# A change to a kernel

A Trainium2 kernel in raw Bass. Each change is traced through the code before it is run; then its result is given, and at the end why.

## The inputs

From the reference program:

~~~python
kernel_name = 'mk_xattn_seq_d4_seqx_r8_0d7540'
~~~

The reference program's inputs, by name, type and shape:

~~~text
x: float32 [8, 128, 128]
ctx_1024: float32 [8, 128, 128]
mask_BxS2_ff1: float32 [8, 128]
L0_xattn_wq: float32 [128, 128]
L0_xattn_wk: float32 [128, 128]
L0_xattn_wv: float32 [128, 128]
L0_xattn_wo: float32 [128, 128]
L0_xattn_bo: float32 [128]
L0_xattn_ln_gamma: float32 [128]
L0_xattn_ln_beta: float32 [128]
L1_xattn_wq: float32 [128, 1024]
L1_xattn_wk: float32 [128, 1024]
L1_xattn_wv: float32 [128, 1024]
L1_xattn_wo: float32 [1024, 128]
L1_xattn_norm_w: float32 [128]
L2_xattn_qkv_w: float32 [384, 128]
L2_xattn_sa_out_w: float32 [128, 128]
L2_xattn_sa_out_b: float32 [128]
L2_xattn_r_w1: float32 [128, 128]
L2_xattn_r_b1: float32 [128]
L2_xattn_r_w2: float32 [1, 128]
L2_xattn_r_b2: float32 [1]
L2_xattn_ca_in_w: float32 [384, 128]
L2_xattn_ca_in_b: float32 [384]
L2_xattn_ca_out_w: float32 [128, 128]
L2_xattn_ca_out_b: float32 [128]
L2_xattn_ff_w1: float32 [512, 128]
L2_xattn_ff_b1: float32 [512]
L2_xattn_ff_w2: float32 [128, 512]
L2_xattn_ff_b2: float32 [128]
L2_xattn_n1_g: float32 [128]
L2_xattn_n1_b: float32 [128]
L2_xattn_n2_g: float32 [128]
L2_xattn_n2_b: float32 [128]
L2_xattn_n3_g: float32 [128]
L2_xattn_n3_b: float32 [128]
L3_xattn_Wq: float32 [16, 128, 8]
L3_xattn_bq: float32 [16, 8]
L3_xattn_Wk: float32 [16, 128, 8]
L3_xattn_bk: float32 [16, 8]
L3_xattn_Wv: float32 [16, 128, 8]
L3_xattn_bv: float32 [16, 8]
L3_xattn_Wo: float32 [128, 128]
L3_xattn_bo: float32 [128]
L3_xattn_gamma: float32 [128]
L3_xattn_beta: float32 [128]
~~~

## The kernel

This version passes the check below. Parts that the changes do not touch are left out, as marked.

~~~python
from contextlib import ExitStack
import numpy as np
import concourse.bass as bass
from concourse import mybir
P = 128
B = 8
T = B * P
HALF = T // 2
PAIR = 2 * P
H = 16
E = 8
HD = 64
NT = H * HD // P
FF = 512
BLOCK = 64
G = 32
TWO = 96
ROW_SUM = E
N_ITEM = 4 * B
HOLE = 3 * B
HOLES = 1
F32 = mybir.dt.float32
BF16 = mybir.dt.bfloat16
ACT = mybir.ActivationFunctionType
ALU = mybir.AluOpType
AX = mybir.AxisListType
PAD = -1e10
NEG = -float(2 ** 30)
CAUSAL = -1e30
TWO_ONES = float(np.array([0x3F803F80], np.uint32).view(np.float32)[0])
SLOTS = {"q": (0, 0, 0, 1, 1, 2), "k": (0, 1, 2, 0, 1, 0)}
ROW_SLOT = 6
HALVES = ((0, 4), (4, 4))
PAIRS = ((0, 2), (2, 2), (4, 2), (6, 2))
MATS = ["k0", "q0", "v0", "o0", "v1", "a1", "q2", "k2", "v2", "o2", "qc", "kc", "vc", "oc", "q3", "k3",
        "v3", "o3", "r1", "o1", "f1", "f2"]
WIDTH = {"a1": 2 * H * HD, "v1": H * HD, "o1": H * HD, "f1": FF, "f2": FF}
MAT_AT = {}
# ... lines 39 to 42 left out
N_MAT = _at
COLS = ["norm_w", "n1_g", "n1_b", "n2_g", "n2_b", "n3_g", "n3_b", "bq_c", "bk_c", "bq_3", "bk_3",
        "r_b1", "r_w2", "r_b2", "f_b0", "f_b1", "f_b2", "f_b3"]
BIAS_AT = COLS.index("bq_c")
ROWS = ["bo_0", "g_0", "b_0", "bo_2", "bv_c", "bo_c", "b_ff", "bv_3", "bo_3", "g_3", "b_3"]
def build(nc, xt_d, x_d, ctxt_d, mask_d, wmat_d, wcol_d, wrow_d, out_d):
    ctx = ExitStack()
    with ctx:
        def sb(name, shape, dt=F32):
            return ctx.enter_context(nc.sbuf_tensor(name, shape, dt))
        sems = {}
        def sem(name):
            if name not in sems:
                sems[name] = ctx.enter_context(nc.semaphore(name))
            return sems[name]
# ... lines 58 to 61 left out
        r2p = sb("r2p", [P, P])
        wrow = sb("wrow", [P, len(ROWS) * P])
        x = sb("x", [P, B, P])
        resid = sb("resid", [P, B, P])
# ... lines 66 to 72 left out
        qs = sb("qs", [P, 8, T], BF16)
        ks0 = sb("ks0", [P, 8, T], BF16)
        ks1 = sb("ks1", [P, 8, T], BF16)
        qk_even = sb("qk_even", [P, 2, NT, PAIR])
        v1all = sb("v1all", [P, B, H * HD])
        probs = sb("probs", [P, 4, T])
        vall = sb("vall", [P, B, P])
        vpad = sb("vpad", [P, 2, 8, TWO])
        osum = sb("osum", [P, 2, PAIR])
        onorm = sb("onorm", [P, 2, P])
        onT = sb("onT", [P, 2, P])
# ... lines 84 to 98 left out
        sel = sb("sel", [P, 2, 4, P], BF16)
        kaug = sb("kaug", [P, T], BF16)
        mrows = sb("mrows", [B, P])
        mu = sb("mu", [P, 4, B])
        identF = sb("identF", [P, P])
        identB = sb("identB", [P, P], BF16)
        causal = sb("causal", [P, P], BF16)
        masks = sb("masks", [P, 2, 2, P], BF16)
        psum = ctx.enter_context(nc.psum_tensor("psum", [P, 8, 512], F32))
        group = osum[:, 0, 0:BLOCK]
        ks = (ks0, ks1)
        parts = {"q": part_q, "k": part_k}
        def wide_f32(stack, i):
            return stack[:, 2 * i:2 * i + 2, :].rearrange("p c t -> p (c t)").bitcast(F32)
        maskbc = xn[:, :, :].rearrange("p b t -> p (b t)")
        ones = resid[:, 0:4, :].rearrange("p b t -> p (b t)")
        zeros = resid[:, 4:8, :].rearrange("p b t -> p (b t)")
        up = probs[:, 2, 0:HALF].bitcast(BF16).rearrange("p (b c) -> p b c", c=P)
        def bank(n, k=1):
            return psum[:, n, :] if k == 1 else psum[:, n:n + k, :].rearrange("p a n -> p (a n)")
        def mat(name):
            return wmat[:, MAT_AT[name][0]:MAT_AT[name][1]]
        def col(name):
            i = COLS.index(name)
            return wcol[:, i:i + 1]
        def row(name, n=1):
            i = ROWS.index(name)
            return wrow[:, i * P:(i + 1) * P].unsqueeze(1).broadcast_to([P, n, P])
        def tok(ap):
            return ap.rearrange("p (b t) -> p b t", t=P)
        def rg(j):
            return slice(G * j, G * j + G)
        def bt(b):
            return slice(b * P, b * P + P)
        class Layer:
            def __init__(self, n, at, w, scale, vall, k_in, v_in, bv=None, bias=None):
                self.n, self.at, self.scale, self.vall, self.bv = n, at, scale, vall, bv
                self.q, self.k, self.v, self.o = ("q" + w, "k" + w, "v" + w, "o" + w)
                self.k_in, self.v_in = k_in, v_in
                self.slot = at % 2
                self.bq = bcol[:, bias:bias + 1] if bias is not None else None
                self.bk = bcol[:, bias + 1:bias + 2] if bias is not None else None
            MM = {"q": (PAIRS[:2] + HALVES[1:], HALVES[:1] + PAIRS[2:], PAIRS, PAIRS),
                  "k": (PAIRS[:2] + HALVES[1:], HALVES[:1] + PAIRS[2:], HALVES, HALVES)}
            CUT = {"q": (PAIRS[:2] + HALVES[1:], PAIRS, PAIRS, PAIRS),
                   "k": (PAIRS[:2] + HALVES[1:], PAIRS, HALVES, HALVES)}
            def mm_done(self, what, b0):
                name = what[0]
                n = sum(len(u) for u in self.MM[name][:self.at])
                return sem(what), n + 1 + max(i for i, u in enumerate(self.MM[name][self.at]) if u[0] <= b0)
            def cut_done(self, what, b0):
                name = what[0]
                n = sum(len(u) for u in self.CUT[name][:self.at])
                return sem(what), n + 1 + [u[0] for u in self.CUT[name][self.at]].index(b0)
            def stacked(self, name, b):
                starts = [u[0] for u in self.CUT[name][self.at]]
                if b not in starts:
                    return []
                layers = sum(any(u[0] == b for u in c) for c in self.CUT[name][:self.at + 1])
                return [(sem(f"{name}s{b}"), 16 * len(SLOTS[name]) * layers)]
            def v_done(self, what, g):
                return sem(what), 2 * self.at + g + 1
        L0 = Layer("L0", 0, "0", 1.0, vall, ctxT, ctxT)
        L2 = Layer("L2", 1, "2", P ** -0.5, vall, xnT, xnT)
        LC = Layer("LC", 2, "c", E ** -0.5, tok(mat("v1")), ctxT, ctxT, "bv_c", 0)
        L3 = Layer("L3", 3, "3", E ** -0.5, vall, ctxT, ctxT, "bv_3", 2)
        LAYERS = (L0, L2, LC, L3)
        def layer(n):
            return LAYERS[n // B]
        def at(s, lo, hi):
            n = s if s < HOLE else s - HOLES
            return n if lo <= n < hi and not HOLE <= s < HOLE + HOLES else None
        def before(s):
            return min(s, HOLE) - 1 if s < HOLE + HOLES else s - HOLES - 1
        def probs_of(n, half):
            return probs[:, 2 * (n % 2) + half, :]
        def o_bank(n):
            return bank(6 + n % 2)
        def m_turned(n):
            return bank(3)[:, 0:P // 2].bitcast(BF16)
        def data_of_S(n):
            L, b = layer(n), n % B
            ready = L.stacked("q", b) + L.stacked("k", b)
            if n == 0:
                ready += [(sem("kaug_in"), 16), (sem("slots0"), 48)]
            if n == 2:
                ready += [(sem("slots2"), 48)]
            return ready
        FREED = {(0, 1): [L0.v_done("v_out", 1)],
                 (10, 1): [(sem("xnT_T2"), 3)],
                 (11, 0): [L2.mm_done("k_rest", 6), L2.mm_done("q_rest", 6)],
                 (11, 1): [L2.v_done("v_out", 1)],
                 (13, 0): [LC.mm_done("k_rest", 0)], (13, 1): [LC.v_done("v_out", 0)],
                 (14, 0): [LC.mm_done("k_rest", 4)], (16, 0): [LC.v_done("v_out", 1)],
                 (17, 1): [L3.v_done("v_out", 0)], (18, 0): [L3.mm_done("k_rest", 0)],
                 (19, 1): [L3.v_done("v_out", 1)], (20, 0): [L3.mm_done("k_rest", 4)]}
        def freed(n, half, what, count):
            FREED.setdefault((n, half), []).append((what, count))
        V1_EVEN = {1: (0,), 2: (3,), 3: (6,), 4: (9,), 5: (12,), 6: (15,)}
        V1_ODD = {1: (1, 2), 2: (4, 5), 3: (7, 8), 4: (10, 11), 5: (13, 14)}
        for _n in range(B):
            if _n in V1_EVEN:
                freed(_n, 1, sem("v_out_L1"), V1_EVEN[_n][-1] + 1)
            if _n in V1_ODD:
                freed(_n + 1, 0, sem("v_out_L1"), V1_ODD[_n][-1] + 1)
        freed(7, 0, sem("a_out"), 2)
        freed(7, 1, sem("a_out"), 3)
        for _p in range(4):
            freed(14 + 2 * _p, 1, sem("xnT_TC"), _p + 1)
            freed(15 + 2 * _p, 0, *LC.mm_done("q_rest", 2 * _p))
        def item_of(s):
            return s if s < HOLE else max(HOLE, s - HOLES)
# ... lines 211 to 217 left out
        def S_ready(e, n, half):
            if half == 0:
                for what, count in data_of_S(n):
                    e.wait_ge(what, count)
            if n == B:
                e.wait_ge(L1("exp_done"), 2 * B - 1 + half)
            elif n > 0:
                e.wait_ge(sem("max_done"), 2 * n + half - 1)
            if half and n not in (0, B):
                e.wait_ge(sem("mT_read"), n)
            for what, count in FREED.get((n, half), []):
                e.wait_ge(what, count)
        def T_ready(e, n, half):
            if n == 0 and half == 0:
                e.wait_ge(sem("maskbc"), 3)
                e.wait_ge(*L0.mm_done("q_rest", 2))
            if 2 * n + half:
                e.wait_ge(sem("exp_done"), 2 * n + half)
        def heads(half):
            return [(c, r, slice(HD * r, HD * r + HD), 2 * c + half) for c in range(4) for r in range(2)]
        def pe_mask(e, at, turned, stop):
            for c in range(2):
                for r in range(2):
                    rows = slice(BLOCK * r, BLOCK * r + BLOCK)
                    out = bank(at + r).rearrange("p (h c t) -> p h c t", h=4, c=2)[:, :, c, :]
                    mm = e.matmul(out, masks[rows, turned, c, :],
                                  identB[rows, rows].unsqueeze(1).broadcast_to([BLOCK, 4, BLOCK]),
                                  start=False, stop=stop, skip_group_check=True)
            return mm
        def pe_masks(e, to):
            for c in range(2):
                cols = slice(BLOCK * c, BLOCK * c + BLOCK)
                for r in range(2):
                    rows = slice(BLOCK * r, BLOCK * r + BLOCK)
                    e.matmul(bank(to)[rows, bt(c)], causal[:, cols], identB[:, :], start=True, stop=True)
                    mm = e.matmul(bank(to)[rows, bt(2 + c)], identB[:, cols], causal[:, :], start=True, stop=True)
            mm.then_inc(sem("masks_mm"), 1)
        def pe_scores(e, n, half, m, mhalf):
            if m is not None:
                M, b = layer(m), m % B
                T_ready(e, m, mhalf)
                for c, r, rows, i in heads(mhalf):
                    e.matmul(bank(4 + r)[:, bt(c)], ks[M.slot][rows, i, bt(b)], qs[rows, i, bt(b)],
                             start=(c == 0), stop=False, skip_group_check=True)
                if M is L2:
                    pe_mask(e, 4, 1, False)
                e.wait_ge(sem("mT_read"), m + 1)
                for i in range(4):
                    for a in range(2):
                        rows = slice(HD * a, HD * a + HD)
                        mm = e.matmul(bank(4 + a)[:, bt(i)], sel[rows, mhalf, i, :], mrow[rows, m % 2, :],
                                      start=False, stop=True, skip_group_check=True)
                mm.then_inc(sem("T_mm"), 1)
            if n is not None:
                L, b = layer(n), n % B
                S_ready(e, n, half)
                for c, r, rows, i in heads(half):
                    s_mm = e.matmul(bank(2 * half + r)[:, bt(c)], qs[rows, i, bt(b)], ks[L.slot][rows, i, bt(b)],
                                    start=(c == 0), stop=L is not L2, skip_group_check=True)
                if L is L2:
                    s_mm = pe_mask(e, 2 * half, 0, True)
                s_mm.then_inc(sem("S_mm"), 1)
        def pe_mT(e, n):
            e.wait_ge(sem("split_done"), n + 1)
            e.transpose(m_turned(n), mp[:, n % 2, :], identB[:, :]).then_inc(sem("mT_mm"), 1)
        def pe_V(e, n):
            e.wait_ge(sem("exp_done"), 2 * n + 2)
# ... lines 285 to 295 left out
            for half in range(2):
                for a in range(2):
                    for c in range(4):
                        pt = probs_of(n, half)[:, bt(2 * c + a)]
                        mm = e.matmul(o_bank(n)[rg(c), bt(half)], vpad[:, n % 2, 4 * half + c, G * a:G * a + G], pt,
                                      start=(a == 0), stop=(a == 1), skip_group_check=True)
            mm.then_inc(sem("V_mm"), 1)
        def pe_back(e, n):
            e.wait_ge(sem("osum"), n + 1)
            for half in range(2):
                mm = e.transpose(o_bank(n)[:, bt(2 + half)], osum[:, n % 2, bt(half)], identF[:, :])
            mm.then_inc(sem("back_mm"), 1)
        def pe_onT(e, n):
            e.wait_ge(sem("onorm"), n + 1)
            e.transpose(o_bank(n)[:, 0:P], onorm[:, n % 2, :], identF[:, :]).then_inc(sem("onT_mm"), 1)
        def pe_z(e, n):
            e.wait_ge(sem("onT"), n + 1)
            e.matmul(o_bank(n)[:, P:2 * P], onT[:, n % 2, :], mat(layer(n).o),
                     start=True, stop=True).then_inc(sem("z_mm"), 1)
# ... lines 315 to 333 left out
        def act_mrow(e, n):
            e.wait_ge(sem("mT_mm"), n + 1)
            if n >= 2:
                e.wait_ge(sem("T_mm"), 2 * n - 2)
            e.copy(mrow[:, n % 2, :], m_turned(n)).then_inc(sem("mT_read"), 1)
        def act_exp(e, n, half):
            e.wait_ge(sem("T_mm"), 2 * n + half + 1)
            if n >= 2:
                e.wait_ge(sem("V_mm"), n - 1)
            e.activation(probs_of(n, half), bank(4, 2), ACT.Exp, scale=layer(n).scale)\
             .then_inc(sem("exp_done"), 1)
        def act_osum(e, n):
            e.wait_ge(sem("V_mm"), n + 1)
            if n >= 2:
                e.wait_ge(sem("back_mm"), n - 1)
            e.copy(osum[:, n % 2, :], o_bank(n)[:, 0:PAIR]).then_inc(sem("osum"), 1)
        def act_onT(e, n):
            e.wait_ge(sem("onT_mm"), n + 1)
            if n >= 2:
                e.wait_ge(sem("z_mm"), n - 1)
            e.copy(onT[:, n % 2, :], o_bank(n)[:, 0:P]).then_inc(sem("onT"), 1)
# ... lines 355 to 371 left out
        def pool_v(e, n):
            L, b = layer(n), n % B
            e.wait_ge(*L.v_done("v_out", b // 4))
            if n >= 2:
                e.wait_ge(sem("V_mm"), n - 1)
            e.tensor_copy(
                vpad[:, n % 2, :, :].rearrange("p g (a c) -> p g a c", a=2)[:, :, :, 0:E],
                L.vall[:, b, :].rearrange("p (g a d) -> p g a d", a=2, d=E)).then_inc(sem("vpad_in"), 1)
# ... lines 380 to 393 left out
        def pool_attn(e, steps, lo, hi, extra, behind=lambda s: None):
            for s in steps:
                n, n1 = at(s, lo, hi), at(s - 1, lo, hi)
                if n1 is not None:
                    pool_v(e, n1)
                extra(s)
                if n is not None:
                    pool_split(e, n)
                behind(s)
        def dve_max(e, n, half):
            e.wait_ge(sem("S_mm"), 2 * n + half + 1)
            if n >= 2 and half == 0:
                e.wait_ge(sem("split_done"), n - 1)
            e.tensor_reduce(maxs[:, n % 2, 8 * half:8 * half + 8],
                            bank(2 * half, 2).rearrange("p (h k) -> p h k", k=P), AX.X, ALU.max, negate=True)\
             .then_inc(sem("max_done"), 1)
        def dve_norm(e, n):
            o = o_bank(n)[:, PAIR:2 * PAIR].rearrange("p (h r) -> p h r", h=H)
            e.wait_ge(sem("back_mm"), n + 1)
            e.reciprocal(rsum[:, n % 2, :], o[:, :, ROW_SUM]).then_inc(sem("rsum"), 1)
            e.wait_ge(sem("rsum"), n + 1)
            if n >= 2:
                e.wait_ge(sem("onT_mm"), n - 1)
            e.tensor_tensor(onorm[:, n % 2, :].rearrange("p (h d) -> p h d", h=H), o[:, :, 0:E],
                            rsum[:, n % 2, :].unsqueeze(2).broadcast_to([P, H, E]), ALU.mult)\
             .then_inc(sem("onorm"), 1)
        def dve_z(e, n):
            L, b = layer(n), n % B
            e.wait_ge(sem("z_mm"), n + 1)
            e.wait_ge(sem(f"resid_{L.n}"), b // 4 + 1 if L in (L0, L2) else b // 2 + 1)
            e.tensor_tensor(x[:, b, :], o_bank(n)[:, P:2 * P], resid[:, b, :], ALU.add)\
             .then_inc(sem("z_read"), 1)
            dve_stats(e, L.n, b, sem("z_read"), n - b)
        def dve_stats(e, n, b, ready, past=0):
            e.wait_ge(ready, past + b + 1)
            e.bn_stats(stats6[:, b, :], x[:, b, :]).then_inc(sem(f"bn_{n}"), 1)
            e.wait_ge(sem(f"bn_{n}"), b + 1)
            e.bn_aggr(stats[:, b, :], stats6[:, b, :]).then_inc(sem(f"stats_{n}"), 1)
        def dve_attn(e, steps, lo, hi, even, odd, first=lambda s: None, end_of_even=lambda s: None):
            for s in steps:
# ... lines 434 to 445 left out
                odd(s)
        def pool_resid(e, n, bias, b0, nb, ready, count):
            e.wait_ge(sem(ready), count)
            e.tensor_tensor(resid[:, b0:b0 + nb, :], x[:, b0:b0 + nb, :], row(bias, nb), ALU.add)\
             .then_inc(sem(f"resid_{n}"), 1)
# ... lines 451 to 463 left out
        def dve_msq(e, n, src, g):
            bs = slice(2 * g, 2 * g + 2)
            m = sem(f"msq_{n}")
            e.wait_ge(sem(f"stats_{src}"), 2 * g + 2)
            e.tensor_tensor(meansq[:, bs], stats[:, bs, 0], stats[:, bs, 0], ALU.mult).then_inc(m, 1)
            e.wait_ge(m, 2 * g + 1)
            e.tensor_tensor(meansq[:, bs], meansq[:, bs], stats[:, bs, 1], ALU.add).then_inc(m, 1)
        def dve_xn(e, n, kind, b0, nb, i=None):
            e.wait_ge(sem(f"rs_{n}"), 2 * (b0 // nb if i is None else i) + 2)
            for b in range(b0, b0 + nb):
                if kind == "rms":
                    e.tensor_scalar(xn[:, b, :], x[:, b, :], rstd[:, b:b + 1], None, ALU.mult)\
                     .then_inc(sem(f"xn_{n}"), 1)
                else:
                    e.tensor_scalar(xn[:, b, :], x[:, b, :], stats[:, b, 0:1], rstd[:, b:b + 1],
                                    ALU.subtract, ALU.mult).then_inc(sem(f"xn_{n}"), 1)
        def pe_turn(e, n, b0, nb, to, plain=False, c0=0):
            if plain:
                e.wait_ge(sem("ff_read"), b0 // nb + 1)
            else:
                e.wait_ge(sem(f"xn_{n}"), b0 + nb)
            for b in range(nb):
                mm = e.transpose(bank(to)[:, bt(c0 + b)], (x if plain else xn)[:, b0 + b, :], identF[:, :])
            mm.then_inc(sem(f"turn_{n}"), 1)
        def act_turn(e, n, b0, nb, to, gain=None, bias=None, i=None, c0=0):
            e.wait_ge(sem(f"turn_{n}"), (b0 // nb if i is None else i) + 1)
            e.activation(xnT[:, b0 * P:(b0 + nb) * P], bank(to)[:, c0 * P:(c0 + nb) * P], ACT.Identity,
                         scale=col(gain) if gain else 1.0, bias=col(bias) if bias else 0.0)\
             .then_inc(sem(f"xnT_{n}"), 1)
        def pe_proj(e, L, name, b0, nb, to, c0=0):
            src = xnT if name == "q" else L.k_in
            for r in range(2):
                mm = e.matmul(bank(to)[HD * r:HD * r + HD, c0:c0 + nb * P],
                              mat(L.q if name == "q" else L.k)[:, r::2],
                              src[:, b0 * P:(b0 + nb) * P], start=True, stop=True)
            mm.then_inc(sem(f"{name}_mm"), 1)
        def toks(b0, nb):
            return slice(b0 * P, (b0 + nb) * P)
        def rest_of(name, b0, nb):
            return rest_k[:, toks(b0, nb)] if name == "k" else rest_q[:, toks(b0 % 4, nb)]
        def blocks(ap, c):
            return ap.rearrange("p (b c t) -> p b c t", c=2, t=BLOCK)[:, :, c, :]
        def pe_mask_rows(e, b0, nb, to):
            for b in range(b0, b0 + nb):
                mm = e.matmul(bank(to)[:, bt(b - b0)], identF[0:B, b:b + 1].broadcast_to([B, P]), mrows[:, :],
                              start=True, stop=True)
            mm.then_inc(sem("maskbc_mm"), 1)
        def act_mask_rows(e, i, b0, nb, to):
            e.wait_ge(sem("maskbc_mm"), i)
            e.copy(maskbc[:, toks(b0, nb)], bank(to)[:, 0:nb * P]).then_inc(sem("maskbc"), 1)
        def dve_raw(e, b0, nb, to):
            e.wait_ge(*L0.mm_done("k_mm", b0))
            e.wait_ge(sem("maskbc"), b0 // 2 + 1)
            e.tensor_tensor(rest_of("k", b0, nb), bank(to)[:, 0:nb * P], maskbc[:, toks(b0, nb)], ALU.mult)\
             .then_inc(sem("k_raw"), 1)
# ... lines 519 to 563 left out
        def act_p1(e, L, name, b0, nb):
            e.wait_ge(*L.mm_done(f"{name}_rest", b0))
            e.copy(parts[name][:, 1, toks(b0, nb)], rest_of(name, b0, nb)).then_inc(sem(f"{name}_p1"), 1)
            if name == "q" and L in (LC, L3):
                stack_dma(e, L, "q", b0, nb, 1)
        def any_p2(e, L, name, b0, nb):
            e.wait_ge(*L.cut_done(f"{name}_p1", b0))
            e.tensor_tensor(parts[name][:, 2, toks(b0, nb)], rest_of(name, b0, nb), parts[name][:, 1, toks(b0, nb)],
                            ALU.subtract).then_inc(sem(f"{name}_p2"), 1)
        def stack_dma(e, L, name, b0, nb, p):
            if p == 0:
                e.wait_ge(*L.mm_done(f"{name}_p0", b0))
            else:
                e.wait_ge(*L.cut_done(f"{name}_p{p}", b0))
            to = qs if name == "q" else ks[L.slot]
            for n, part in enumerate(SLOTS[name]):
                if part == p:
                    e.dma_start(to[n::8, :, toks(b0, nb)], parts[name][:, p, toks(b0, nb)])\
                     .then_inc(sem(f"{name}s{b0}"), 16)
        def fill_slots(e, b0, nb):
            for to, slot, value in ((ks0, 7, zeros), (qs, 6, ones), (qs, 7, ones)):
                e.dma_start(to[slot::8, :, toks(b0, nb)], value.bitcast(BF16)[:, 0:nb * P])\
                 .then_inc(sem(f"slots{b0}"), 16)
        def stack_up(e, L, name, b0, nb):
            for p in (0, 2) if name == "q" and L in (LC, L3) else (0, 1, 2):
                stack_dma(e, L, name, b0, nb, p)
        def pe_v(e, L, g, to):
            for b in range(4):
                mm = e.matmul(bank(to)[:, bt(b)], L.v_in[:, bt(4 * g + b)], mat(L.v), start=True, stop=True)
            mm.then_inc(sem("v_mm"), 1)
        def act_v(e, L, g, to):
            e.wait_ge(*L.v_done("v_mm", g))
            e.copy(L.vall[:, 4 * g:4 * g + 4, :], tok(bank(to))).then_inc(sem("v_out"), 1)
        def dve_v(e, L, g, to):
            e.wait_ge(*L.v_done("v_mm", g))
            e.tensor_tensor(L.vall[:, 4 * g:4 * g + 4, :], tok(bank(to)), row(L.bv, 4), ALU.add)\
             .then_inc(sem("v_out"), 1)
        qk_of = (qk_even, ks0[:, :, :].rearrange("p c t -> p (c t)").bitcast(F32)
                 .rearrange("p (a i k) -> p a i k", a=2, k=PAIR))
        KIND = {"q": 0, "k": 1}
# ... lines 604 to 608 left out
        def pe_a1(e, g, to):
            for k in range(4):
                mm = e.transpose(bank(to)[:, bt(k)], a1[:, 4 * g + k, :], identF[:, :])
            mm.then_inc(sem("a_mm"), 1)
        def act_a1(e, g, to):
            e.wait_ge(sem("a_mm"), g + 1)
            e.copy(a1[:, 4 * g:4 * g + 4, :], tok(bank(to))).then_inc(sem("a_out"), 1)
        def pe_v1(e, c, to):
            e.matmul(bank(to), ctxT[:, bt(c // 2)], mat("v1")[:, c % 2 * 512:(c % 2 + 1) * 512],
                     start=True, stop=True).then_inc(L1("v_mm"), 1)
        def act_v1(e, c, to):
            e.wait_ge(L1("v_mm"), c + 1)
            e.copy(v1[:, c // 2, c % 2 * 512:(c % 2 + 1) * 512], bank(to)).then_inc(L1("v_out"), 1)
        def chunk_at(i, name, c):
            return 8 * i + 4 * (c // 2) + 2 * (name == "q") + c % 2
        def chunk_bank(i, name, c):
            return 7 if i else chunk_at(i, name, c) % 4
        def pe_chunk(e, i, name, c):
# ... lines 627 to 636 left out
            for t in range(2):
                mm = e.matmul(bank(chunk_bank(i, name, c))[:, t * PAIR:(t + 1) * PAIR],
                              a1[:, 2 * (2 * c + t) + KIND[name], :], src[:, i * PAIR:(i + 1) * PAIR],
                              start=True, stop=True)
            mm.then_inc(L1("c_mm"), 1)
        def act_chunk(e, i, name, c):
            e.wait_ge(L1("c_mm"), chunk_at(i, name, c) + 1)
            e.copy(qk_of[i % 2][:, KIND[name], 2 * c:2 * c + 2, :],
                   bank(chunk_bank(i, name, c)).rearrange("p (t k) -> p t k", t=2)).then_inc(L1("c_out"), 1)
        def chunks(b):
            if b // 2 + 1 >= B // 2:
                return [(), (), (), ()]
            c = 2 * (b % 2)
            return [("k", c), ("k", c + 1), ("q", c), ("q", c + 1)]
        def pe_s1(e, b, half):
            i, bb = b // 2, b % 2
            e.wait_ge(L1("c_out"), chunk_at(i, "q", 2 * half + 1) + 1 if b else 6 + 2 * half)
            if b >= 1:
                e.wait_ge(L1("exp_done"), 2 * b + half - 1)
            qk = qk_of[i % 2]
            for t in range(4):
                for pp in range(2):
                    r = slice(HD * pp, HD * pp + HD)
                    mm = e.matmul(bank(2 * half + pp)[:, bt(t)], qk[r, 0, 4 * half + t, bt(bb)],
                                  qk[r, 1, 4 * half + t, bt(bb)], start=True, stop=True)
            mm.then_inc(L1("s_mm"), 1)
        def pe_turn1(e, b, half):
            e.wait_ge(L1("norm"), 2 * b + half + 1)
            if 2 * b + half >= 1:
                e.wait_ge(L1("pT_out"), 2 * b + half)
            else:
                e.wait_ge(sem("xnT_T1"), 2)
            for s in range(8):
                mm = e.transpose(bank(4, 2)[:, bt(s)], probs[:, half, bt(s)], identF[:, :])
            mm.then_inc(L1("turn_mm"), 1)
        def pe_out1(e, b, half):
# ... lines 673 to 680 left out
            for t in range(4):
                for pp in range(2):
                    h = 8 * half + 2 * t + pp
                    mm = e.matmul(bank(6)[HD * pp:HD * pp + HD, bt(t)],
                                  v1[:, b, h * HD:(h + 1) * HD], pT[:, half, bt(4 * pp + t)],
                                  start=True, stop=True)
            mm.then_inc(L1("pv_mm"), 1)
        def pe_z1(e, b):
            e.wait_ge(L1("o_out"), 2 * b + 2)
            for t in range(NT):
                mm = e.matmul(bank(6)[:, 0:P], on1[b % 2][:, t, :], mat("o1")[:, bt(t)],
                              start=(t == 0), stop=(t == NT - 1))
            mm.then_inc(L1("z_mm"), 1)
# ... lines 694 to 725 left out
        def act_exp1(e, b, half):
            e.wait_ge(L1("max_done"), 2 * b + half + 1)
            if b >= 1:
                e.wait_ge(L1("turn_mm"), 2 * b + half - 1)
            for s in range(8):
                ins = e.activation(probs[:, half, bt(s)], bank(2 * half, 2)[:, bt(s)],
                                   ACT.Exp, bias=maxs[:, b % 2, 8 * half + s:8 * half + s + 1])
            ins.then_inc(L1("exp_done"), 1)
        def act_pT1(e, b, half):
            e.wait_ge(L1("turn_mm"), 2 * b + half + 1)
            if b >= 1:
                e.wait_ge(L1("pv_mm"), 2 * b + half - 1)
            e.copy(pT[:, half, :], bank(4, 2)).then_inc(L1("pT_out"), 1)
        def act_out1(e, b, half):
            e.wait_ge(L1("pv_mm"), 2 * b + half + 1)
            if b >= 2:
                e.wait_ge(L1("z_mm"), b - 1)
            e.copy(on1[b % 2][:, 4 * half:4 * half + 4, :], tok(bank(6))).then_inc(L1("o_out"), 1)
# ... lines 744 to 771 left out
        def dve_max1(e, b, half):
            e.wait_ge(L1("s_mm"), 2 * b + half + 1)
            if b == 0 and half == 0:
                e.wait_ge(sem("split_done"), B)
            e.tensor_reduce(maxs[:, b % 2, 8 * half:8 * half + 8],
                            bank(2 * half, 2).rearrange("p (h k) -> p h k", k=P), AX.X, ALU.max, negate=True)\
             .then_inc(L1("max_done"), 1)
        def dve_norm1(e, b, half):
            n = 2 * b + half + 1
            p8 = probs[:, half, :].rearrange("p (h k) -> p h k", k=P)
            sums = mres[:, half, 0, 0:8]
            rec = mres[:, half, 1, 0:8]
            e.wait_ge(L1("exp_done"), n)
            e.tensor_reduce(sums, p8, AX.X, ALU.add).then_inc(L1("sum"), 1)
            e.wait_ge(L1("sum"), n)
            e.reciprocal(rec, sums).then_inc(L1("rec"), 1)
            e.wait_ge(L1("rec"), n)
            e.tensor_tensor(p8, p8, rec.unsqueeze(2).broadcast_to([P, 8, P]), ALU.mult).then_inc(L1("norm"), 1)
        def dve_z1(e, b):
            e.wait_ge(L1("z_mm"), b + 1)
            e.tensor_tensor(x[:, b, :], bank(6)[:, 0:P], x[:, b, :], ALU.add).then_inc(L1("z_read"), 1)
            dve_stats(e, "L1", b, L1("z_read"))
# ... lines 794 to 813 left out
        def pe_f1(e, p):
            e.wait_ge(sem("xnT_TF"), p + 1)
            for c in range(4):
                mm = e.matmul(bank(c // 2)[:, c % 2 * PAIR:(c % 2 + 1) * PAIR], mat("f1")[:, bt(c)],
                              xnT[:, p * PAIR:(p + 1) * PAIR], start=True, stop=True)
                if c % 2:
                    mm.then_inc(sem("h_mm"), 1)
        def act_relu(e, p, c):
            e.wait_ge(sem("h_mm"), 2 * p + 1)
            e.activation(hT[:, p % 2, c, :], bank(0)[:, bt2(c)], ACT.Relu, bias=col(f"f_b{c}"))\
             .then_inc(sem("h_act"), 1)
        def dve_relu(e, p, c):
            e.wait_ge(sem("h_mm"), 2 * p + 2)
            e.tensor_scalar(hT[:, p % 2, c, :], bank(1)[:, bt2(c)], col(f"f_b{c}"), 0.0, ALU.add, ALU.max)\
             .then_inc(sem("h_dve"), 1)
        def bt2(c):
            return slice(c % 2 * PAIR, (c % 2 + 1) * PAIR)
        def pe_f2(e, p):
            e.wait_ge(sem("h_act"), 2 * p + 2)
            e.wait_ge(sem("h_dve"), 2 * p + 2)
            for b in range(2):
                for c in range(4):
                    mm = e.matmul(bank(2)[:, bt(b)], hT[:, p % 2, c, bt(b)], mat("f2")[:, bt(c)],
                                  start=(c == 0), stop=(c == 3))
            mm.then_inc(sem("f2_mm"), 1)
        def dve_ff(e, p):
            e.wait_ge(sem("f2_mm"), p + 1)
            e.wait_ge(sem("resid_FF"), p + 1)
            bs = slice(2 * p, 2 * p + 2)
            e.tensor_tensor(x[:, bs, :], tok(bank(2)[:, 0:PAIR]), resid[:, bs, :], ALU.add).then_inc(sem("ff_read"), 1)
        def free(e, s, odd):
            n = before(s + 1) if odd else before(s)
            e.wait_ge(sem("max_done"), 2 * n + 1 if odd else 2 * n + 2)
        block = ctx.enter_context(nc.Block())
        @block.sync
        def _(e):
            c0, c1, c2, c3 = MAT_AT["v0"][0], MAT_AT["v1"][0], MAT_AT["a1"][0], MAT_AT["q2"][0]
            e.dma_start(wmat[:, 0:c0], wmat_d[:, 0:c0]).then_inc(sem("in_w0"), 16)
            e.dma_start(ctxT[:, 0:PAIR], ctxt_d[:, 0:PAIR]).then_inc(sem("in_ctx0"), 16)
            e.dma_start(ctxT[:, PAIR:T], ctxt_d[:, PAIR:T]).then_inc(sem("in_ctx1"), 16)
            e.dma_start(xnT[:, PAIR:T], xt_d[:, PAIR:T]).then_inc(sem("in_xT1"), 16)
            e.wait_ge(sem("fill"), 2)
            fill_slots(e, 0, 2)
            e.dma_start(wmat[:, c0:c1], wmat_d[:, c0:c1]).then_inc(sem("in_v0"), 16)
            stack_up(e, L0, "k", 0, 2)
            stack_dma(e, L0, "q", 0, 2, 2)
            e.wait_ge(sem("kaug_out"), 1)
            e.dma_start(ks0[ROW_SLOT::8, :, :], kaug[:, :]).then_inc(sem("kaug_in"), 16)
            fill_slots(e, 2, 6)
            for p in range(3):
                stack_dma(e, L0, "k", 2, 2, p)
                stack_dma(e, L0, "q", 2, 2, p)
            e.dma_start(x[:, :, :], x_d).then_inc(sem("in_x"), 16)
            e.dma_start(wrow[:, :], wrow_d.partition_broadcast(P)).then_inc(sem("in_rows"), 16)
            stack_up(e, L0, "k", 4, 4)
            stack_up(e, L0, "q", 4, 4)
            e.dma_start(wcol[:, :], wcol_d).then_inc(sem("in_cols"), 16)
            e.dma_start(wmat[:, c2:c3], wmat_d[:, c2:c3]).then_inc(sem("in_a1"), 16)
            e.dma_start(wmat[:, c3:N_MAT], wmat_d[:, c3:N_MAT]).then_inc(sem("in_w2"), 16)
            r0 = MAT_AT["r1"][0]
            for r in range(2):
                rows = slice(HD * r, HD * r + HD)
                e.dma_start(bcol[rows, :], wcol_d[r::2, BIAS_AT:BIAS_AT + 4]).then_inc(sem("in_bias"), 16)
                e.dma_start(r1p[rows, :], wmat_d[r::2, r0:r0 + P]).then_inc(sem("in_r1"), 16)
            e.wait_ge(sem("ks1_zero"), 1)
            for b0, nb in PAIRS[:2]:
                stack_up(e, L2, "k", b0, nb)
            for b0, nb in PAIRS[:2]:
                stack_up(e, L2, "q", b0, nb)
            for b0, nb in PAIRS[2:]:
                stack_up(e, L2, "k", b0, nb)
                stack_up(e, L2, "q", b0, nb)
            e.wait_ge(sem("ks0_zero"), 4)
            stack_up(e, LC, "k", 0, 4)
            stack_up(e, LC, "k", 4, 4)
# ... lines 889 to 901 left out
        def _(e):
            p = sem("pre")
            e.memset(identF[:, :], 0.0).then_inc(p, 1)
            e.memset(identB[:, :], 0.0).then_inc(p, 1)
            e.wait_ge(p, 2)
            e.affine_select(out=identF[:, :], in_=identF[:, :], compare_op=ALU.not_equal, fill=1.0,
                            base=0, pattern=[[-1, P]], channel_multiplier=1).then_inc(sem("identF"), 1)
            e.affine_select(out=identB[:, :], in_=identB[:, :], compare_op=ALU.not_equal, fill=1.0,
                            base=0, pattern=[[-1, P]], channel_multiplier=1).then_inc(sem("identB"), 1)
            e.wait_ge(sem("up"), 3)
            e.memset(mp[:, :, :], 0.0).then_inc(p, 1)
            e.memset(vpad[:, :, :, :], 0.0).then_inc(p, 1)
            e.memset(small[:, 0:1], -0.5).then_inc(p, 1)
            e.memset(causal[:, :], 0.0).then_inc(p, 1)
            e.wait_ge(p, 6)
            e.memset(vpad[:, :, :, :].rearrange("p w g (a c) -> p (w g) a c", a=2)[:, :, :, ROW_SUM:ROW_SUM + 1], 1.0)\
             .then_inc(sem("vpad_one"), 1)
            def extra0(s):
                if s == 0:
                    e.affine_select(out=causal[:, :], in_=causal[:, :], compare_op=ALU.is_ge, fill=CAUSAL,
                                    base=0, pattern=[[-1, P]], channel_multiplier=1).then_inc(sem("causal"), 1)
                if s == 3:
                    e.wait_ge(sem("in_rows"), 16)
                    e.wait_ge(sem("slots0"), 48)
                    e.wait_ge(sem("slots2"), 48)
                    for g in range(2):
                        pool_resid(e, "L0", "bo_0", 4 * g, 4, "in_x", 16)
                if s in (3, 4, 5, 6):
                    e.memset(wide_f32(ks1, s - 3), 0.0)
                if s == 7:
                    e.memset(small[:, 1:2], 1.0).then_inc(sem("ks1_zero"), 1)
                if 5 <= s <= 11 and s % 2:
                    pool_rstd(e, "N0", "L0", "ln", 1e-5, s - 5, 2)
                if 6 <= s <= 12 and s % 2 == 0:
                    pool_rstd(e, "T1", "X1", "rms", 1e-6, s - 6, 2)
            pool_attn(e, range(0, 13), 0, B, extra0)
            pool_rstd(e, "T2", "L1", "ln", 1e-5, 0, 4, 0)
            any_p2(e, L2, "k", 0, 2)
            any_p2(e, L2, "k", 2, 2)
            m = sem("masks")
            e.wait_ge(sem("keep"), 1)
            e.wait_ge(sem("causal"), 1)
            e.wait_ge(sem("ks1_zero"), 1)
            one = small[:, 1:2].broadcast_to([P, 2])
            mine = kmine[:, 0:1].broadcast_to([P, 2])
            e.wait_ge(sem("kmine"), 2)
# ... lines 948 to 959 left out
            def extra2(s):
# ... lines 961 to 966 left out
                if s in (8, 9, 10, 11):
                    e.wait_ge(L1("s_mm"), 2 * B)
                    e.memset(wide_f32(ks0, s - 8), 0.0).then_inc(sem("ks0_zero"), 1)
                if 13 <= s <= 19 and s % 2:
                    pool_rstd(e, "TC", "L2", "ln", 1e-5, s - 13, 2)
# ... lines 972 to 982 left out
                    pool_rstd(e, "N3", "L3", "ln", 1e-5, s - 30, 2)
            def behind2(s):
                if s in (9, 11):
                    any_p2(e, L2, "k", s - 5, 2)
                    any_p2(e, L2, "q", s - 5, 2)
                if s in (13, 14):
                    any_p2(e, LC, "k", 4 * (s - 13), 4)
                if s in (18, 20):
                    any_p2(e, L3, "k", 2 * (s - 18), 4)
            pool_attn(e, range(8, 37), B, N_ITEM, extra2, behind2)
        @block.tensor
        def _(e):
            e.wait_ge(sem("identF"), 1)
            e.wait_ge(sem("in_mrows"), 16)
            e.transpose(bank(2)[:, 0:B], mrows[:, :], identF[0:B, 0:B]).then_inc(sem("mask_mm"), 1)
            pe_mask_rows(e, 0, 2, 4)
            e.wait_ge(sem("in_w0"), 16)
            e.wait_ge(sem("in_ctx0"), 16)
            pe_proj(e, L0, "k", 0, 2, 0)
            e.wait_ge(sem("in_xT0"), 16)
            pe_proj(e, L0, "q", 0, 2, 1)
            pe_mask_rows(e, 2, 2, 6)
            e.wait_ge(sem("identB"), 1)
            e.wait_ge(sem("up"), 3)
            kb = bank(3).bitcast(BF16)
            for b in range(B):
                mm = e.transpose(kb[:, bt(b)], up[:, b, :], identB[:, :])
            mm.then_inc(sem("kaug_mm"), 1)
            e.wait_ge(sem("in_ctx1"), 16)
            e.wait_ge(sem("maskbc"), 1)
            pe_proj(e, L0, "k", 2, 2, 4)
            e.wait_ge(sem("in_xT1"), 16)
            pe_proj(e, L0, "q", 2, 2, 5)
            e.wait_ge(sem("in_v0"), 16)
            pe_v(e, L0, 0, 2)
            e.wait_ge(sem("kaug_out"), 1)
            pe_v(e, L0, 1, 3)
            e.wait_ge(sem("sel"), 1)
            e.wait_ge(sem("vpad_one"), 1)
            def even0(s):
                if s == 1:
                    e.wait_ge(sem("in_v1"), 16)
                for c in V1_EVEN.get(s, ()):
                    free(e, s, 0)
                    pe_v1(e, c, 2)
                if s == 7:
                    free(e, s, 0)
                    pe_a1(e, 2, 2)
                if s == 8:
                    free(e, 7, 1)
                    e.wait_ge(sem("a_out"), 4)
                    e.wait_ge(sem("xnT_T1"), 1)
                    pe_chunk(e, 0, "k", 0)
                    pe_chunk(e, 0, "k", 1)
                if s == 9:
                    e.wait_ge(L1("c_out"), 2)
                    pe_chunk(e, 0, "k", 2)
                    pe_chunk(e, 0, "k", 3)
            def odd0(s):
                if s == 0:
                    pe_proj(e, L0, "q", 4, 4, 7)
                    e.wait_ge(sem("k_raw"), 2)
                    pe_mask_rows(e, 4, 4, 4)
                    e.wait_ge(sem("maskbc"), 2)
                    pe_proj(e, L0, "k", 4, 4, 6)
# ... lines 1048 to 1168 left out
            def ahead2(s):
                if 22 <= s <= 28 and s % 2 == 0:
                    free(e, s, 0)
                    pe_turn(e, "TF", s - 22, 2, 3, c0=2)
# ... lines 1173 to 1178 left out
            pe_proj(e, L2, "k", 4, 2, 7)
            pe_proj(e, L2, "q", 4, 2, 7, PAIR)
            pe_attn(e, range(10, 37), B, N_ITEM, even2, odd2, ahead2)
        @block.scalar
        def _(e):
            e.dma_start(mrows[:, :], mask_d.rearrange("(b t) -> b t", t=P)).then_inc(sem("in_mrows"), 16)
            e.dma_start(xnT[:, 0:PAIR], xt_d[:, 0:PAIR]).then_inc(sem("in_xT0"), 16)
            e.wait_ge(sem("identF"), 1)
            e.copy(small[:, 2:3], identF[:, 0:1]).then_inc(sem("warm"), 1)
# ... lines 1188 to 1201 left out
            act_p1(e, L0, "k", 2, 2)
            act_p1(e, L0, "q", 2, 2)
            act_p0(e, L0, "q", 4, 4, 7)
            act_mask_rows(e, 3, 4, 4, 4)
            def even0(s):
                if s == 1:
                    act_p0(e, L0, "k", 4, 4)
                for c in V1_EVEN.get(s, ()):
                    act_v1(e, c, 2)
                if s == 7:
                    act_a1(e, 2, 2)
                if s == 8:
                    act_chunk(e, 0, "k", 0)
                    act_chunk(e, 0, "k", 1)
                if s == 9:
                    act_chunk(e, 0, "k", 2)
                    act_chunk(e, 0, "k", 3)
            def odd0(s):
                if s == 1:
                    act_p1(e, L0, "q", 4, 4)
                    act_p1(e, L0, "k", 4, 4)
                for i, c in enumerate(V1_ODD.get(s, ())):
                    act_v1(e, c, i)
                if s == 6:
                    act_a1(e, 0, 0)
                    act_a1(e, 1, 1)
                if s == 7:
                    act_a1(e, 3, 0)
                    e.wait_ge(sem("in_cols"), 16)
                    act_turn(e, "T1", 0, 2, 1, "norm_w")
                if s == 8:
                    act_chunk(e, 0, "q", 0)
                    act_chunk(e, 0, "q", 1)
                if s == 9:
                    act_chunk(e, 0, "q", 2)
                    act_chunk(e, 0, "q", 3)
                    act_exp1(e, 0, 0)
            act_attn(e, range(0, 10), 0, B, even0, odd0)
            act_osum(e, B - 1)
            act_exp1(e, 0, 1)
            act_turn(e, "T1", 2, 2, 4, "norm_w")
            act_onT(e, B - 1)
            def during1(b, place):
# ... lines 1245 to 1290 left out
            def odd2(s):
                if s == 9:
                    e.wait_ge(*L2.mm_done("q_mm", 4))
                    act_p0(e, L2, "k", 4, 2, 7)
                    act_p0(e, L2, "q", 4, 2, 7, PAIR)
                if s == 10:
                    act_p0(e, L2, "k", 6, 2, 0)
# ... lines 1298 to 1309 left out
            def first2(s, half):
                if half == 0 and 15 <= s <= 21 and s % 2:
                    act_p1(e, LC, "q", s - 15, 2)
                if half and 24 <= s <= 30 and s % 2 == 0:
                    act_p1(e, L3, "q", s - 24, 2)
            act_attn(e, range(9, 37), B, N_ITEM, even2, odd2, first2)
        @block.vector
        def _(e):
            e.memset(up[:, :, :], 0.0).then_inc(sem("up"), 1)
            e.memset(ones, TWO_ONES).then_inc(sem("fill"), 1)
            e.memset(zeros, 0.0).then_inc(sem("fill"), 1)
            u = sem("mask_split")
            e.wait_ge(sem("mask_mm"), 1)
            e.tensor_scalar(mu[:, 0, :], bank(2)[:, 0:B], -1.0, -PAD, ALU.add, ALU.mult).then_inc(u, 1)
            e.wait_ge(u, 1)
            e.wait_ge(sem("up"), 1)
            part = [up[:, :, :].rearrange("p b (r x) -> p b r x", r=2)[:, :, :, 8 * k:8 * k + 8] for k in range(3)]
            def wide(k):
                return mu[:, k, :].unsqueeze(2).unsqueeze(3).broadcast_to([P, B, 2, 8])
            e.tensor_copy(part[0], wide(0)).then_inc(u, 1)
            e.wait_ge(u, 2)
            e.tensor_tensor(mu[:, 1, :], mu[:, 0, :], part[0][:, :, 0, 0], ALU.subtract).then_inc(u, 1)
            e.wait_ge(u, 3)
            e.tensor_copy(part[1], wide(1)).then_inc(sem("up"), 1)
            e.wait_ge(sem("up"), 2)
            e.tensor_tensor(mu[:, 2, :], mu[:, 1, :], part[1][:, :, 0, 0], ALU.subtract).then_inc(u, 1)
            e.wait_ge(u, 4)
            e.tensor_copy(part[2], wide(2)).then_inc(sem("up"), 1)
            dve_raw(e, 0, 2, 0)
            dve_rest(e, L0, "k", 0, 2)
            dve_rest(e, L0, "q", 0, 2, 1)
            any_p2(e, L0, "k", 0, 2)
            any_p2(e, L0, "q", 0, 2)
            e.wait_ge(sem("kaug_mm"), 1)
            e.tensor_copy(kaug[:, :], bank(3).bitcast(BF16)).then_inc(sem("kaug_out"), 1)
            dve_raw(e, 2, 2, 4)
            c = sem("picked")
            e.wait_ge(sem("identF"), 1)
            e.tensor_reduce(group, identF[:, :].rearrange("p (a c) -> p c a", c=BLOCK), AX.X, ALU.add)\
             .then_inc(c, 1)
            e.wait_ge(c, 1)
            for h in range(2):
                e.tensor_reduce(pick[:, 4 * h:4 * h + 4],
                                group[:, G * h:G * h + 12].rearrange("p (k i) -> p i k", i=4), AX.X, ALU.add)\
                 .then_inc(c, 1)
            e.wait_ge(c, 3)
            e.tensor_copy(sel[:, :, :, :].rearrange("p h i t -> p (h i) t"),
                          pick[:, :].unsqueeze(2).broadcast_to([P, 8, P])).then_inc(sem("sel"), 1)
            dve_rest(e, L0, "k", 2, 2)
            dve_rest(e, L0, "q", 2, 2, 5)
            def norm0(p):
                e.wait_ge(sem("rs_N0"), 2 * p + 2)
                for b in (2 * p, 2 * p + 1):
                    e.scalar_tensor_tensor(out=xn[:, b, :], in0=x[:, b, :], scalar=stats[:, b, 0:1],
                                           in1=row("g_0")[:, 0, :], op0=ALU.subtract, op1=ALU.mult)\
                     .then_inc(sem("scaled"), 1)
                for b in (2 * p, 2 * p + 1):
                    e.wait_ge(sem("scaled"), b + 1)
# ... lines 1368 to 1373 left out
            def even0(s):
                if s == 1:
                    dve_rest(e, L0, "k", 4, 4)
                if s == 2:
                    any_p2(e, L0, "k", 4, 4)
                    any_p2(e, L0, "q", 4, 4)
                if s in (6, 8):
                    dve_xn(e, "T1", "rms", s - 6, 2)
            def odd0(s):
                if s == 0:
                    any_p2(e, L0, "k", 2, 2)
                    any_p2(e, L0, "q", 2, 2)
                    dve_raw(e, 4, 4, 6)
                    dve_rest(e, L0, "q", 4, 4, 7)
                if s in (5, 7):
                    norm0((s - 5) // 2)
                if s == 9:
                    dve_max1(e, 0, 0)
# ... lines 1392 to 1425 left out
            def even2(s):
                if s == 9:
                    dve_z1(e, B - 1)
                if s == 13:
                    dve_v(e, LC, 0, 2)
                if s in (17, 19):
                    dve_v(e, L3, (s - 17) // 2, 2)
                if 23 <= s <= 29 and s % 2:
                    dve_ff(e, (s - 23) // 2)
            def output(b0):
                bs, n = slice(b0, b0 + 2), b0 // 2
                dve_xn(e, "N3", "ln", b0, 2)
                e.wait_ge(sem("xn_N3"), b0 + 2)
                e.tensor_tensor(xn[:, bs, :], xn[:, bs, :], row("g_3", 2), ALU.mult).then_inc(sem("aff3"), 1)
                e.wait_ge(sem("aff3"), n + 1)
                e.tensor_tensor(xn[:, bs, :], xn[:, bs, :], row("b_3", 2), ALU.add).then_inc(sem("out_ready"), 1)
            def odd2(s):
                if s == 9:
                    e.wait_ge(*L2.mm_done("q_p0", 4))
                    dve_rest(e, L2, "k", 4, 2, 7)
                    dve_rest(e, L2, "q", 4, 2, 7, PAIR)
                    dve_xn(e, "T2", "ln", 6, 2, 2)
                if 13 <= s <= 19 and s % 2:
# ... lines 1449 to 1465 left out
            def late(s):
                if 21 <= s <= 27 and s % 2:
                    dve_xn(e, "TF", "ln", s - 21, 2)
            def first2(s):
                if 15 <= s <= 21 and s % 2:
                    any_p2(e, LC, "q", s - 15, 2)
            def end_of_even(s):
                if 24 <= s <= 30 and s % 2 == 0:
                    dve_rest(e, L3, "q", s - 24, 2, 2)
                    any_p2(e, L3, "q", s - 24, 2)
# ... lines 1476 to 1478 left out
def kernel(**inputs):
# ... lines 1480 to 1482 left out
    def by_feature(w):
        s = w.shape[:-1]
        return w.reshape(*s, 4, 4, E).swapaxes(-1, -3).reshape(*s, P)
# ... lines 1486 to 1519 left out
    arrays = {
# ... lines 1521 to 1525 left out
        "wcol": np.stack([cols[c] for c in COLS], axis=1),
        "wrow": np.concatenate([rows[r] for r in ROWS]),
    }
    nc = _bacc.Bacc("TRN2", target_bir_lowering=False, num_devices=1)
    args, arr = [], {}
    for name, v in arrays.items():
        arr[f"in_{name}"] = np.ascontiguousarray(v)
        args.append(nc.dram_tensor(f"in_{name}", v.shape, F32, kind="ExternalInput").ap())
    args.append(nc.dram_tensor("out_x", (B, P, P), F32, kind="ExternalOutput").ap())
# ... lines 1535 to 1538 left out
~~~

## The check

Each version is built for the chip and then run in the instruction-level simulator with its race detector on. The run must end, and the outputs must be finite and agree with the reference within bounds. A version can fail by a data race, a semaphore race, a deadlock, NaN or inf, wrong values, a read of memory that it has not written, or a refusal by the build. The simulator fills memory that was never written with NaN and refuses most reads of bytes that still belong to an earlier tile.

## Change 1, to the kernel above

~~~diff
--- before.py
+++ after.py
@@ -182,7 +182,7 @@
             if n == 0:
                 ready += [(sem("kaug_in"), 16), (sem("slots0"), 48)]
             if n == 2:
-                ready += [(sem("slots2"), 48)]
+                ready += [(sem("slots2"), 64)]
             return ready
         FREED = {(0, 1): [L0.v_done("v_out", 1)],
                  (10, 1): [(sem("xnT_T2"), 3)],
@@ -858,13 +858,13 @@
             stack_up(e, L0, "k", 0, 2)
             stack_dma(e, L0, "q", 0, 2, 2)
             e.wait_ge(sem("kaug_out"), 1)
-            e.dma_start(ks0[ROW_SLOT::8, :, :], kaug[:, :]).then_inc(sem("kaug_in"), 16)
+            e.dma_start(ks0[ROW_SLOT::8, :, 0:PAIR], kaug[:, 0:PAIR]).then_inc(sem("kaug_in"), 16)
             fill_slots(e, 2, 6)
+            e.wait_ge(sem("kaug_out"), 2)
+            e.dma_start(ks0[ROW_SLOT::8, :, PAIR:T], kaug[:, PAIR:T]).then_inc(sem("slots2"), 16)
             for p in range(3):
                 stack_dma(e, L0, "k", 2, 2, p)
                 stack_dma(e, L0, "q", 2, 2, p)
-            e.dma_start(x[:, :, :], x_d).then_inc(sem("in_x"), 16)
-            e.dma_start(wrow[:, :], wrow_d.partition_broadcast(P)).then_inc(sem("in_rows"), 16)
             stack_up(e, L0, "k", 4, 4)
             stack_up(e, L0, "q", 4, 4)
             e.dma_start(wcol[:, :], wcol_d).then_inc(sem("in_cols"), 16)
@@ -923,7 +923,7 @@
                 if s == 3:
                     e.wait_ge(sem("in_rows"), 16)
                     e.wait_ge(sem("slots0"), 48)
-                    e.wait_ge(sem("slots2"), 48)
+                    e.wait_ge(sem("slots2"), 64)
                     for g in range(2):
                         pool_resid(e, "L0", "bo_0", 4 * g, 4, "in_x", 16)
                 if s in (3, 4, 5, 6):
@@ -1007,6 +1007,8 @@
             kb = bank(3).bitcast(BF16)
             for b in range(B):
                 mm = e.transpose(kb[:, bt(b)], up[:, b, :], identB[:, :])
+                if b == 1:
+                    mm.then_inc(sem("kaug_mm"), 1)
             mm.then_inc(sem("kaug_mm"), 1)
             e.wait_ge(sem("in_ctx1"), 16)
             e.wait_ge(sem("maskbc"), 1)
@@ -1015,7 +1017,7 @@
             pe_proj(e, L0, "q", 2, 2, 5)
             e.wait_ge(sem("in_v0"), 16)
             pe_v(e, L0, 0, 2)
-            e.wait_ge(sem("kaug_out"), 1)
+            e.wait_ge(sem("kaug_out"), 2)
             pe_v(e, L0, 1, 3)
             e.wait_ge(sem("sel"), 1)
             e.wait_ge(sem("vpad_one"), 1)
@@ -1220,6 +1222,8 @@
                 if s == 1:
                     act_p1(e, L0, "q", 4, 4)
                     act_p1(e, L0, "k", 4, 4)
+                    e.dma_start(x[:, :, :], x_d).then_inc(sem("in_x"), 16)
+                    e.dma_start(wrow[:, :], wrow_d.partition_broadcast(P)).then_inc(sem("in_rows"), 16)
                 for i, c in enumerate(V1_ODD.get(s, ())):
                     act_v1(e, c, i)
                 if s == 6:
@@ -1341,7 +1345,9 @@
             any_p2(e, L0, "k", 0, 2)
             any_p2(e, L0, "q", 0, 2)
             e.wait_ge(sem("kaug_mm"), 1)
-            e.tensor_copy(kaug[:, :], bank(3).bitcast(BF16)).then_inc(sem("kaug_out"), 1)
+            e.tensor_copy(kaug[:, 0:PAIR], bank(3).bitcast(BF16)[:, 0:PAIR]).then_inc(sem("kaug_out"), 1)
+            e.wait_ge(sem("kaug_mm"), 2)
+            e.tensor_copy(kaug[:, PAIR:T], bank(3).bitcast(BF16)[:, PAIR:T]).then_inc(sem("kaug_out"), 1)
             dve_raw(e, 2, 2, 4)
             c = sem("picked")
             e.wait_ge(sem("identF"), 1)
~~~

### Trace

1. The diff, hunk by hunk.
- `data_of_S`: at n == 2 the wait on `slots2` goes from 48 to 64.
- sync: the `kaug` DMA into `ks0[ROW_SLOT::8]` splits at column PAIR = 256. The first part increments `kaug_in`. The second waits for `kaug_out` 2 and increments `slots2`. The DMAs of `x` and `wrow` leave this queue.
- gpsimd `extra0(3)`: wait on `slots2` 48 -> 64.
- tensor: in the transposes to bank 3, `kaug_mm` now gets an increment at b == 1 and another after b == 7.
- tensor: the wait before `pe_v(e, L0, 1, 3)` becomes `kaug_out` 2.
- scalar `odd0(1)`: gains the `x` and `wrow` DMAs.
- vector: the copy from bank 3 to `kaug` splits into [0:256] after `kaug_mm` 1 and [256:1024] after `kaug_mm` 2.

2. `slots2` count. `fill_slots(e, 2, 6)` issues three DMAs with `.then_inc(sem(f"slots{b0}"), 16)`, giving 48. The new DMA adds 16, for 64. Both printed waits ask for the full 64, so no partial sum of four DMAs in flight can satisfy one early. `slots0` stays at 3 x 16 = 48. The counts close.

3. Are the row-slot bytes ready for each score block? Block n reads `ks[L.slot][rows, i, bt(b)]`. Blocks 0 and 1 read columns 0..255, written by the first DMA; n == 0 waits for `kaug_in` 16. Block 2 starts at column 256, and its `data_of_S(2)` waits for `slots2` 64. Blocks 3..7 come later on PE. Transposed scores T of block m use the same columns, and `T_ready` for m >= 1 waits for `exp_done` counts produced after the earlier work. Does T(2) precede S(2)? `T_ready(2, 0)` needs `exp_done` 4, while its row maxima `mT_read` 3 come from `max_done` of S(2). This closes through `e.wait_ge(sem("mT_read"), m + 1)` only for the later matmuls; the scheduling lines of `pe_attn` are left out, but its S half for m is what the order `before(s)` implies. The wait attached to S(2) has not moved, so the new columns are covered wherever the old slots 6 and 7 were.

4. DMA shapes. Destination `ks0[6::8, :, 256:1024]` has 16 partitions x 8 x 768 = 98304 elements. Source `kaug[:, 256:1024]` has 128 x 768 = 98304. The order is the same as for the whole copy: partition 8g + c of the source goes to partition g, chunk c. The first part gives 16 x 8 x 256 = 128 x 256. Partition steps stay in dim 0. Both are bf16 to bf16, so a hardware-generated DMA needs no cast.

5. `kaug` source order. DVE copies [0:256] with `kaug_out` 1 and sync reads exactly those columns after its wait for 1. DVE then writes only [256:1024], disjoint from the first DMA's source. Sync reads that after `kaug_out` 2. No two of these touch the same SBUF bytes unordered.

6. Cycle check. Sync waits for `kaug_out` 2 before `stack_dma(e, L0, "k", 2, 2, p)`. DVE reaches 2 once PE has run all eight transposes, which need `identB` and `up` 3, both raised by their engines before any wait on the later sync DMAs. PE's transposes precede its own wait for `kaug_out` 2. No cycle.

7. The moved loads. ACT issues `x` and `wrow` in `odd0(1)` after `act_p1(e, L0, "q", 4, 4)` and `act_p1(e, L0, "k", 4, 4)`. Pool reads them at s == 3 after `in_rows` 16 and `in_x` 16. Do the `act_p1` waits depend on Pool's s == 3? They need `q_rest` and `k_rest` from `dve_rest(e, L0, "q", 4, 4, 7)` in `odd0(0)` and `dve_rest(e, L0, "k", 4, 4)` in `even0(1)`, both before s == 3. DVE writes `x` in `dve_z` only after `resid_L0`, which Pool raises after `in_x`. DVE reads `wrow` in `norm0` after `rs_N0`, raised by Pool later than its `in_rows` wait. The loads close. The Trainium skill's DMA page lists ACT as an issuer of plain HWDGE DMAs, so the engine is legal.

8. Reuse of bank 3 by PE. `pe_v(e, L0, 1, 3)` overwrites the whole bank after `kaug_out` 2, so both DVE reads have ended. With a count of 1 here the second copy would have been exposed; the diff raised it to 2. Closed.

9. The early read of bank 3. Eight transposes write `kb = bank(3).bitcast(BF16)`: b = 0 fills bf16 columns 0..127 (bytes 0..255), b = 1 bytes 256..511, b = 2 bytes 512..767, b = 7 bytes 1792..2047. All lie in one 2 KiB bank, on all 128 partitions. PE raises `kaug_mm` to 1 on b == 1 and goes straight on to b = 2..7 with no wait. DVE does `e.wait_ge(sem("kaug_mm"), 1)` and then reads `bank(3).bitcast(BF16)[:, 0:PAIR]`. Bytes 0..511 are complete, since PE matmuls complete in order. The bytes differ from those PE still writes; the bank and the four quadrants do not.

10. Does anything else order DVE's first copy after transposes 2..7? DVE's preceding work is `dve_raw(e, 0, 2, 0)`, needing `k_mm` 1 and `maskbc` 1; then the `dve_rest` and `any_p2` calls for blocks 0..1, needing projections and `k_p1`/`q_p1` from ACT. The PE side of these is `pe_proj` k and q for 0..1, issued before `pe_mask_rows(e, 2, 2, 6)` and before the transposes. `dve_rest` is left out, but L0 block 0 has no printed PE input later than the q projection. The next PE increment after the transposes is `k_mm` for blocks 2..3, waited for in `dve_raw(e, 2, 2, 4)`, after the copies. So no wait covers b = 2..7 before the first read. In time, the DVE and ACT work usually takes longer than the six short transposes; that is luck of latency, not an order.

11. Does sharing a bank at disjoint columns count? The Trainium skill's PSUM page says a TensorE write and a VectorE read on the same bank and quadrant collide even at disjoint columns, with an error and wrong data, and that PSUM must be guarded by bank and quadrant, not address. The kernel guards elsewhere this way: ACT's `odd2(9)` waits for `L2.mm_done("q_mm", 4)` before reading the k half of bank 7, because q is still being written at columns 256..511.

12. The second DVE copy waits for `kaug_mm` 2, on the last transpose, so it is ordered after all PE writes. Only the first copy is exposed.

13. Weighing. Counts, shapes, SBUF order and moved loads close. The remaining fault is the VectorE read of bank 3 columns 0..255 against PE transposes b = 2..7 into the same bank, unordered by any semaphore. A detector that follows semaphores should report it; one that looks only at actual overlap in time might miss it, since DVE tends to arrive late. The forecast is a PSUM bank conflict, met early in the prologue.

Verdict before the run: it fails with a data race (chance of passing: 27 in 100).

### Result

The version failed with a data race.

~~~text
PsumBankConflict: PSUM bank conflict (core 0): DVE READ(psum) and the earlier PE WRITE(psum) both use PSUM bank 3, partitions 0-31, and nothing orders them: the earlier instruction is PE instruction #17 and engine DVE is only synchronized with PE instructions through #11.
Prior Instruction I-871 :  PE Matmult out=[dt.bfloat16@psum_set+3968:[[8192, 128], [1, 128]]] in=[dt.bfloat16@identB_set:[[128, 128], [1, 128]], dt.bfloat16@probs_set+4992:[[8192, 128], [1, 128]]] start_tensor_calc=True stop_tensor_calc=True is_transpose=True tile_size=(128, 128) tile_position=(0, 0)  update:S[kaug_mm]++1
Current Instruction I-5843 : DVE TensorCopy wait:S[kaug_mm]>=1 out=[dt.bfloat16@kaug_set:[[1024, 128], [1, 256]]] in=[dt.bfloat16@psum_set+3072:[[8192, 128], [1, 256]]]  update:S[kaug_out]++1
~~~

## Trying a fix

Steps 9 to 11 found this. Output offset 3968 is bank 3's 3072 plus 7 * 128: PE #17 is transpose b = 7, while `kaug_mm` 1 covers DVE only through #11, b = 1. Blocks 2..7 need another bank; bank 7's next writer follows `kaug_out` 2.

~~~diff
--- before.py
+++ after.py
@@ -1005,6 +1005,6 @@
             e.wait_ge(sem("identB"), 1)
             e.wait_ge(sem("up"), 3)
-            kb = bank(3).bitcast(BF16)
             for b in range(B):
+                kb = bank(3 if b < 2 else 7).bitcast(BF16)
                 mm = e.transpose(kb[:, bt(b)], up[:, b, :], identB[:, :])
                 if b == 1:
@@ -1348,5 +1348,5 @@
             e.tensor_copy(kaug[:, 0:PAIR], bank(3).bitcast(BF16)[:, 0:PAIR]).then_inc(sem("kaug_out"), 1)
             e.wait_ge(sem("kaug_mm"), 2)
-            e.tensor_copy(kaug[:, PAIR:T], bank(3).bitcast(BF16)[:, PAIR:T]).then_inc(sem("kaug_out"), 1)
+            e.tensor_copy(kaug[:, PAIR:T], bank(7).bitcast(BF16)[:, PAIR:T]).then_inc(sem("kaug_out"), 1)
             dve_raw(e, 2, 2, 4)
             c = sem("picked")
~~~

The first copy then reads bank 3 after its last transpose, and PE fills bank 7 meanwhile. The second copy reads bank 7 after `kaug_mm` 2, and `pe_proj(e, L0, "q", 4, 4, 7)` follows PE's wait for `kaug_out` 2. No wait is added, so no new cycle arises. The risk is a left-out use of bank 7 in the prologue, or a fault in the moved loads; both look small. Chance of passing: 86 in 100.

The patched version passed the check.

The patched version passes, so the simulator found nothing else in the split DMAs, the counts or the moved loads; it was not run on a chip. The patch cures the fault and adds no wait, so the early copy of blocks 0 and 1 can still overlap the later transposes. It gives up bank 7 in the prologue. Another bank is not the only way: a PE wait for `kaug_out` 1 after `b == 1` would also order the read before the later writes, at the price of that overlap. That wait was not run.

## Why change 1 failed

The Trainium skill's PSUM page gives the deciding rule: guard PSUM by bank and quadrant, not by address. Before the change the only `kaug_mm` increment sat on the last of the eight transposes, so DVE's wait for 1 covered them all.

By that page, an actual overlap on a chip raises `PSUM_COLLISION`, and the read mostly returns wrong data. Whether the timing would overlap was not run.

The trace in hindsight. Steps 9 to 11 decided it, and they hold. The result settles the doubt in step 13 whether the detector needs a real overlap in time: it reported "nothing orders them". Step 10 leaned on `dve_rest`, which is left out, and the message closes that gap. Step 3 rested on `pe_attn`, whose scheduling lines are left out, and step 7 used `norm0`, which is partly left out, and `pool_rstd`, whose definition is left out. The patched version keeps the split row-slot DMA and the moved loads, so the simulator accepts both.

To carry over. When one completion increment over several PE writes is split so that a reader can start earlier, check which PSUM bank and quadrant the remaining writes use, because accesses from two engines to one bank and quadrant must be ordered even at disjoint columns. Order them by a semaphore, or move the remaining writes to another bank.
